# Multi-head self-attention layer followed by a pooled non-local attention layer

A Trainium2 kernel in raw Bass, and a series of changes to it. Each change is traced through the code, then its result is given.

For each batch and each group of four heads, `projection` computes q, k and v, splits q and k into fp16 high and low halves in `staged`, and has SP stack those halves into `KS`, `QS2` and `q_dram`. `attention` then walks 8 query chunks of 32 key tiles: PE writes scores, ACT applies Exp three units at a time into `P`, a ring of 24 units (6 tiles), and PE multiplies the tiles with `V`. The row sums are shared: DVE adds 24 tiles of each chunk into `acc`, DMAs issued by gpsimd gather the other 8 into `accD`, and PE reduces both with `ones` in `sums_of_dma` and `sums_of_acc`. Engines are ordered by semaphores only: `slot_free` guards ring reuse, `s_o_free` and `s_l_free` guard the two PSUM banks behind `both`, and `s_sum` tells DVE and gpsimd that the sums have been taken.

## The inputs

The reference program's inputs, by name, type and shape:

~~~text
x: float32 [2, 256, 64, 64]
L0_conv_w_qkv: float32 [768, 256]
L0_conv_w_proj: float32 [256, 256]
L1_conv_g_w: float32 [256, 256]
L1_conv_g_b: float32 [256]
L1_conv_theta_w: float32 [64, 64]
L1_conv_theta_b: float32 [64]
L1_conv_phi_w: float32 [64, 192]
L1_conv_phi_b: float32 [64]
L1_conv_W_w: float32 [256, 256]
L1_conv_W_b: float32 [256]
L1_conv_bn_gamma: float32 [256]
L1_conv_bn_beta: float32 [256]
L1_conv_bn_mean: float32 [256]
L1_conv_bn_var: float32 [256]
~~~

## The kernel

This version passes the check below. Parts that the changes do not touch are left out, as marked.

~~~python
from collections import namedtuple
from contextlib import ExitStack
import concourse.bass as bass
from concourse import mybir
ALU = mybir.AluOpType
ACT = mybir.ActivationFunctionType
AX = mybir.AxisListType
F32 = mybir.dt.float32
F16 = mybir.dt.float16
BF16 = mybir.dt.bfloat16
I32 = mybir.dt.int32
B, C, H, W = 2, 256, 64, 64
N = H * W
CT = C // 128
HEADS, D = 8, 32
G = 4
NG = HEADS // G
CH = 512
NC = N // CH
JT = N // 128
CM = C // 4
M = N // 4
MT = M // 128
LP = G * CH // 128
EPS = 1e-5
QS = 16.0
MW = 1024.0
MW1 = 256.0
SCORE1 = 1.0 / (QS * QS)
PS = 1024.0
WS = 256.0
YS = 1.0 / (QS * WS)
LIMIT = 60.0
SCORE = 1.0 / (QS * QS * float(D) ** 0.5)
GROUP = 3
RING = 24
SUM_D = [2, 6, 9, 13, 16, 20, 23, 27]
SUM_V = [j for j in range(JT) if j not in SUM_D]
ADDS = len(SUM_V) - 1
UNITS = NC * JT * G
GROUPS = -(-UNITS // GROUP)
def group_size(k):
    return min(GROUP, UNITS - k * GROUP)
def exps_through(c, j):
    return ((c * JT + j) * G + G - 1) // GROUP + 1
def adds_through(j):
    return max(1, sum(1 for t in SUM_V if t <= j) - 1)
def halves_by(k):
    if k == GROUPS - 1:
        return 2 * NC * JT
    halves = min(k * GROUP // 2, 2 * (min((k + 1) * GROUP, UNITS) // G))
    return halves - (halves % (2 * JT) in (1, 2 * JT - 1))
BY_DMA = [3, 4, 5, 6]
BY_PE = [c for c in range(NC) if c not in BY_DMA]
BUFFERS = range(4)
SIDES = [("g", c, k) for c in range(NC) for k in range(CT)] + [("gt", m, 0) for m in range(MT)]
SIDES.insert(16, ("turn", 0, 0))
TURNED = SIDES.index(("turn", 0, 0))
FIRST = 3
SIDES_AT = [[] for _ in range(JT)]
for _s in range(FIRST, len(SIDES)):
    SIDES_AT[(_s - FIRST) * (JT - 1) // (len(SIDES) - FIRST)].append(_s)
assert SUM_V[:2] == [0, 1] and RING % GROUP == 0 and RING % G == 0
Part = namedtuple("Part", "tensor tensor_end scalar vector vector_end gpsimd sync sems signals")
KB = 1024
def conv_seq(nc, x, wqkv, wproj, gw, tw, pw, ww, vectors, biases, out, r_dram, r1_dram):
    x_v = x.rearrange("b (t p) n -> b p t n", p=128)
    out_v = out.rearrange("b (t p) n -> b p t n", p=128)
    with ExitStack() as root:
        used = {}
        def unique(name):
            used[name] = used.get(name, 0) + 1
            return name if used[name] == 1 else f"{name}_{used[name]}"
        def sb(ctx, name, shape, dt=F32):
            return ctx.enter_context(nc.sbuf_tensor(unique(name), shape, dt))
        def sem(ctx, name):
            return ctx.enter_context(nc.semaphore(unique(name)))
        scores6 = root.enter_context(nc.psum_tensor("scores6", [128, 6 * CH], F32))
        bank = [scores6[:, i * 3 * CH:(i + 1) * 3 * CH] for i in range(2)]
        psOL = root.enter_context(nc.psum_tensor("psOL", [128, 2 * CH], F32))
        psO, psL = psOL[:, 0:CH], psOL[:, CH:2 * CH]
        def slot(i):
            return scores6[:, (i % 6) * CH:(i % 6 + 1) * CH]
        wq = [sb(root, f"wq_{n}", [128, CT, 3 * C], F16) for n in ("hi", "lo")]
        wp_sb = sb(root, "wp_sb", [128, CT, C])
        cw = [sb(root, f"cw_{n}", [128, CT, CM + CM + C], F16) for n in ("hi", "lo")]
        col = sb(root, "col", [128, CT, 8])
        tb_sb = sb(root, "tb_sb", [CM, 2])
        sA = sb(root, "sA", [128, CT, 4])
        ident = sb(root, "ident", [128, 128])
        ones = sb(root, "ones", [128, D])
        spread = sb(root, "spread", [64, 128])
        X = sb(root, "X", [128, CT, N])
        O = sb(root, "O", [128, CT, N])
        heads = sb(root, "heads", [128, 128], BF16)
        worst = sb(root, "worst", [1, B * NG + 1])
        safe = sb(root, "safe", [1, 1], I32)
        L = sb(root, "L", [128, CH])
        Ls = sb(root, "Ls", [128, NG, NC, LP])
        bound = sb(root, "bound", [128, 4])
        arena = sb(root, "arena", [128, 32 * KB])
        def view(at, shape, dt=F32):
            size = 4 if dt == F32 else 2
            flat = arena[:, at // 4:(at + size * shape[0] * shape[1] * shape[2]) // 4]
            flat = flat if dt == F32 else flat.bitcast(dt)
            return flat.rearrange("p (a b c) -> p a b c", b=shape[1], c=shape[2])
        SECOND_AT = 48 * KB
        RING_AT = 56 * KB
        LATE = 82 * KB
        SUMS_AT = RING_AT + 2 * KB * RING
        KS = view(0, (1, G, N), F16)[:, 0]
        QS2 = [view(32 * KB + 4 * KB * k, (1, G, CH), F16)[:, 0] for k in range(2)]
        V = view(40 * KB, (1, JT, G * D))[:, 0]
        Xl = view(RING_AT, (1, CT, N), F16)[:, 0]
        sq = [view(RING_AT + 16 * KB + 2 * KB * k, (1, 2, CH), BF16)[:, 0] for k in range(2)]
        most = view(RING_AT + 20 * KB, (1, 2, CH), BF16)[:, 0]
        top = view(RING_AT + 22 * KB, (1, 1, CH), BF16)[:, 0, 0]
        staged = [view(RING_AT + 24 * KB + 4 * KB * k, (2, 2, CH), F16) for k in range(2)]
        Xh = view(RING_AT + 32 * KB, (1, CT, N), F16)[:, 0]
        P = view(RING_AT, (1, RING, CH))[:, 0]
        acc = [view(SUMS_AT + 8 * KB * k, (1, G, CH))[:, 0] for k in range(2)]
        accD = view(SUMS_AT + 16 * KB, (1, G, CH))[:, 0]
        wq32 = view(SUMS_AT, (1, CT, 3 * C))[:, 0]
        cw32 = view(SUMS_AT + 8 * KB, (1, CT, CM + CM + C))[:, 0]
        q_dram = nc.dram_tensor("q_parts", (2, 128, N), F16, kind="Internal").ap()
        tw_sb, pw_sb, gw_sb = cw32[:, 0, 0:CM], cw32[:, :, CM:2 * CM], cw32[:, :, 2 * CM:]
        s_wq = sem(root, "s_wq")
        s_wqs = sem(root, "s_wqs")
        s_w = sem(root, "s_w")
        s_zero = sem(root, "s_zero")
        s_sp = sem(root, "s_sp")
        s_id = sem(root, "s_id")
        s_hd = sem(root, "s_hd")
        s_cw = sem(root, "s_cw")
        s_sq0 = sem(root, "s_sq0")
        s_bn = sem(root, "s_bn")
        s_clean = sem(root, "s_clean")
        s_past = sem(root, "s_past")
        s_x = [sem(root, f"s_x{c}") for c in range(NC)]
        loads = [(wp_sb[:], wproj.rearrange("(t p) o -> p t o", p=128)),
                 (gw_sb, gw.rearrange("(t p) o -> p t o", p=128)),
                 (col[:, :, 0:6], vectors.rearrange("(t p) k -> p t k", p=128)),
# ... lines 143 to 145 left out
        LOADED = 16 * (len(loads) + len(small))
        SPREAD = 2 + 16 * 2 * G
        once = [s_wq, s_wqs, s_w, s_zero, s_sp, s_id, s_hd, s_cw, s_sq0, s_bn, s_clean, s_past] + s_x
        def load_x(sp, b, c):
            cs = slice(c * CH, (c + 1) * CH)
            sp.dma_start(X[:, :, cs], x_v[b, :, :, cs]).then_inc(s_x[c], 16)
        def end_phase(sems):
            with nc.Block() as block:
                @block.gpsimd
                def _(pool):
                    for s in sems[0::5]:
                        pool.sem_clear(s)
                @block.vector
                def _(dve):
                    for s in sems[1::5]:
                        dve.sem_clear(s)
                @block.scalar
                def _(act):
                    for s in sems[2::5]:
                        act.sem_clear(s)
                @block.tensor
                def _(pe):
                    for s in sems[3::5]:
                        pe.sem_clear(s)
                @block.sync
                def _(sp):
                    for s in sems[4::5]:
                        sp.sem_clear(s)
        def keep_busy(bank, times):
            for _ in range(times):
                nc.tensor.matmul(bank, wq[0][:, 0, 0:128], wq[0][:, 0, 0:CH], start=True, stop=True)
# ... lines 177 to 191 left out
        def gpsimd_setup(pool):
            nc.gpsimd.memset(ident[:], 0.0).then_inc(s_id, 1)
            pool.wait_ge(s_id, 1)
            nc.gpsimd.affine_select(out=ident[:], in_=ident[:], compare_op=ALU.not_equal, fill=1.0,
                                    base=0, pattern=[[-1, 128]], channel_multiplier=1).then_inc(s_id, 1)
# ... lines 197 to 209 left out
        def scalar_setup(act):
            act.wait_ge(s_wq, 16)
            nc.scalar.activation(wq[0][:], wq32, ACT.Copy, scale=WS).then_inc(s_wqs, 1)
        def scalar_weights(act):
            act.wait_ge(s_w, LOADED)
            nc.scalar.activation(cw[0][:], cw32, ACT.Copy, scale=WS).then_inc(s_cw, 1)
        def scalar_deviation(act):
            act.wait_ge(s_bn, 2)
            nc.scalar.activation(sA[:, :, 0], sA[:, :, 1], ACT.Sqrt).then_inc(s_sq0, 1)
# ... lines 219 to 236 left out
        def projection(g):
# ... lines 238 to 246 left out
            s_st = [sem(root, f"s_stacked{k}_{g}") for k in range(2)]
            def stacked(c):
                return 16 * (1 + 6 * G + (1 + 3 * G) * (c // 2))
            def both_units(c):
                return scores6[:, 3 * c % 6 * CH:(3 * c % 6 + 2) * CH].rearrange("p (k n) -> p k n", n=CH)
# ... lines 252 to 286 left out
            def scalar(act, loaded, room, q_free):
                def high(c):
                    cs = slice(c * CH, (c + 1) * CH)
                    if loaded:
                        act.wait_ge(s_x[c], loaded)
                    nc.scalar.activation(Xh[:, :, cs], X[:, :, cs], ACT.Copy, scale=QS).then_inc(s_xh, 1)
# ... lines 293 to 295 left out
                for c in range(NC):
# ... lines 297 to 301 left out
                    if c >= 2:
                        act.wait_ge(s_st[c % 2], stacked(c - 2))
                    nc.scalar.activation(staged[c % 2][:, :, 0, :], both_units(c), ACT.Copy, scale=1.0 / WS
                                         ).then_inc(s_hi, 1)
                    if c >= 2:
                        act.wait_ge(s_nx, max(1, c - 2))
                    act.wait_ge(s_hi, c + 1)
                    nc.scalar.activation(sq[c % 2], staged[c % 2][:, :, 0, :], ACT.Square).then_inc(s_sq, 1)
                    act.wait_ge(s_vm, c + 1)
                    nc.scalar.activation(V[:, 4 * c:4 * c + 4, :].rearrange("p j n -> p (j n)"), slot(3 * c + 2),
                                         ACT.Copy, scale=1.0 / (QS * WS)).then_inc(s_ve, 1)
            def vector(dve, between):
                def largest(c):
                    dve.wait_ge(s_sq, c + 1)
                    if c >= 2:
                        dve.wait_ge(s_nx, c - 1)
                    nc.vector.tensor_tensor(most, most if c >= 2 else sq[0], sq[c % 2], ALU.max).then_inc(s_nx, 1)
                def low(c):
                    cs = slice(c * CH, (c + 1) * CH)
                    dve.wait_ge(s_xh, c + 1)
                    nc.vector.scalar_tensor_tensor(out=Xl[:, :, cs], in0=X[:, :, cs], scalar=QS, in1=Xh[:, :, cs],
                                                   op0=ALU.mult, op1=ALU.subtract).then_inc(s_xl, 1)
# ... lines 324 to 326 left out
                for c in range(NC):
                    if c + 1 < NC:
                        low(c + 1)
                    dve.wait_ge(s_hi, c + 1)
                    nc.vector.scalar_tensor_tensor(out=staged[c % 2][:, :, 1, :], in0=both_units(c), scalar=1.0 / WS,
                                                   in1=staged[c % 2][:, :, 0, :], op0=ALU.mult, op1=ALU.subtract
                                                   ).then_inc(s_ev, 1)
                    if c >= 2:
                        largest(c - 1)
                largest(NC - 1)
                dve.wait_ge(s_nx, NC - 1)
                nc.vector.tensor_tensor(top, most[:, 0, :], most[:, 1, :], ALU.max).then_inc(s_nx, 1)
            def sync(sp):
                for c in range(NC):
                    cs = slice(c * CH, (c + 1) * CH)
                    sp.wait_ge(s_ev, c + 1)
                    for h in range(G):
                        heads_rows = slice(h * D, (h + 1) * D)
                        for r, part in enumerate((0, 0, 1)):
                            sp.dma_start(KS[r * D:(r + 1) * D, h, cs], staged[c % 2][heads_rows, 1, part, :]
                                         ).then_inc(s_st[c % 2], 16)
                        if c < 2:
                            for r, part in enumerate((0, 1, 0)):
                                sp.dma_start(QS2[c][r * D:(r + 1) * D, h, :], staged[c][heads_rows, 0, part, :]
                                             ).then_inc(s_st[c], 16)
                    sp.dma_start(q_dram[:, :, cs].rearrange("s p n -> p s n"), staged[c % 2][:, 0, :, :]
                                 ).then_inc(s_st[c % 2], 16)
            sems = [s_mm, s_ev, s_hi, s_xh, s_xl, s_sq, s_nx, s_vm, s_ve] + s_st
            signals = dict(ev=s_ev, ve=s_ve, nx=s_nx, st=s_st, stacked=stacked)
            return Part(tensor, None, scalar, vector, None, None, sync, sems, signals)
        def attention(g, ready_for, ahead):
            s_ev, s_ve, s_nx, s_st, stacked = (ready_for.signals[n] for n in ("ev", "ve", "nx", "st", "stacked"))
            s_dma = [sem(root, f"s_dma{k}_{g}") for k in range(2)]
            s_ready = sem(root, f"s_ready_{g}")
# ... lines 361 to 373 left out
            def both(c):
                return (psO, psL)[c % 2]
            def sums_of_acc(pe, c):
                pe.wait_ge(s_add, (c + 1) * ADDS)
                for h in range(G):
                    last = nc.tensor.matmul(both(c)[h * D:(h + 1) * D, :], ones[:], acc[c % 2][:, h, :],
                                            start=False, stop=True)
                last.then_inc(s_sum, 1)
            def sums_of_dma(pe, c):
                pe.wait_ge(s_o_free, c + 1)
                for k in range(2):
                    pe.wait_ge(s_dma[k], 16 * len(SUM_D) * (c + 1))
                for h in range(G):
                    last = nc.tensor.matmul(both(c)[h * D:(h + 1) * D, :], ones[:], accD[:, h, :],
                                            start=True, stop=False)
                last.then_inc(s_sum, 1)
            def tensor(pe, free):
                def scores(k):
                    for i in range(group_size(k)):
                        n, h = divmod(k * GROUP + i, G)
                        c, j = divmod(n, JT)
                        if h == 0 and c == 0 and j % 4 == 0:
                            pe.wait_ge(s_st[j // 4 % 2], stacked(j // 4))
                        if h == 0 and j == 0 and c == 1:
                            pe.wait_ge(s_st[1], stacked(1))
                        if h == 0 and j == 0 and c >= 2:
                            pe.wait_ge(s_q[c % 2], 48 * (c // 2))
                        for m in range(4):
# ... lines 402 to 405 left out
                def values(n, lo, hi):
                    c, j = divmod(n, JT)
                    if j == 0 and lo == 0 and c >= 2:
                        pe.wait_ge(s_l_free, c - 1)
                    if j == 0 and lo == 0 and c == 1:
                        pe.wait_ge(s_b, 3)
                    r = n * G % RING
# ... lines 413 to 415 left out
                    if hi == CH:
                        last.then_inc(s_pv, 1)
                if free:
                    pe.wait_ge(*free)
                keep_busy(guard, 7)
                pe.wait_ge(s_ev, NC - 1)
                pe.wait_ge(s_ve, NC - 1)
                scores(0)
                keep_busy(guard, 3)
                pe.wait_ge(s_ev, NC)
                pe.wait_ge(s_ve, NC)
                scores(1)
                for k in range(GROUPS):
                    pe.wait_ge(s_exp, k + 1)
                    if k + 2 < GROUPS:
                        scores(k + 2)
                    if k == 0:
                        pe.wait_ge(s_nx, NC)
                        nc.tensor.matmul(guard, heads[:], top, start=True, stop=True).then_inc(s_tr, 1)
                    if k == 2:
                        pe.wait_ge(s_b, 2)
                        pe.wait_ge(s_id, 2)
                        nc.tensor.transpose(guard[0:1, 0:128], bound[:, 2:3], ident[:, :]).then_inc(s_tr, 1)
                    for c in range(NC - 1):
                        if k == exps_through(c, JT - 1) + 3:
                            sums_of_dma(pe, c)
                        if k == exps_through(c, JT - 1) + 6:
                            sums_of_acc(pe, c)
                    at, end = halves_by(k - 1) if k else 0, halves_by(k)
                    while at < end:
                        n, odd = divmod(at, 2)
                        if odd or at + 1 == end:
                            values(n, odd * CH // 2, (odd + 1) * CH // 2)
                            at += 1
                        else:
                            values(n, 0, CH)
                            at += 2
            def tensor_end(pe):
                sums_of_dma(pe, NC - 1)
                sums_of_acc(pe, NC - 1)
            def slot_free(act, m):
                c, j = divmod(m, JT)
                act.wait_ge(s_pv, m + 1)
                if j in SUM_D:
                    for k in range(2):
                        act.wait_ge(s_dma[k], 16 * (c * len(SUM_D) + SUM_D.index(j) + 1))
                else:
                    act.wait_ge(s_add, c * ADDS + adds_through(j))
            def room(act):
                for m in range(NC * JT - RING // G, NC * JT - RING // G + 2):
                    slot_free(act, m)
            def scalar(act):
                for k in range(GROUPS):
                    u, size = k * GROUP, group_size(k)
                    act.wait_ge(s_ready, k + 1)
                    if u == 6:
                        act.wait_ge(s_nx, NC)
                    if u == 12:
                        for c in (NC - 2, NC - 1):
                            act.wait_ge(s_st[c % 2], stacked(c))
                    for m in range(u, u + size):
                        if m % G == 0 and m >= RING:
                            slot_free(act, (m - RING) // G)
                    nc.scalar.activation(P[:, u % RING:u % RING + size, :],
                                         bank[k % 2][:, 0:size * CH].rearrange("p (u n) -> p u n", n=CH),
                                         ACT.Exp, scale=SCORE).then_inc(s_exp, 1)
            def output_out(dve, c):
                dve.wait_ge(s_pv, (c + 1) * JT)
                nc.vector.tensor_copy(O[:, g, c * CH:(c + 1) * CH], both(c)).then_inc(s_o_free, 1)
            def sums_out(dve, c):
                dve.wait_ge(s_sum, (c + 1) * 2)
                if c:
                    dve.wait_ge(s_out, 16 * c)
                elif ahead:
                    dve.wait_ge(ahead.signals["out"], 16 * NC)
                nc.vector.tensor_copy(L[:], both(c)).then_inc(s_l_free, 1)
            def vector(dve, at, room):
                dve.wait_ge(s_tr, 1)
                nc.vector.tensor_reduce(bound[:, 0:1], guard, AX.X, ALU.max).then_inc(s_b, 1)
                dve.wait_ge(s_b, 1)
                nc.vector.tensor_tensor(bound[:, 2:3], bound[:, 0:1], bound[:, 0:1], ALU.mult).then_inc(s_b, 1)
                dve.wait_ge(s_tr, 2)
                nc.vector.tensor_reduce(worst[:, at:at + 1], guard[0:1, 0:128], AX.X, ALU.max).then_inc(s_b, 1)
                if room:
                    dve.wait_ge(*room)
                for c in range(NC):
                    for n in range(ADDS):
                        if n == 5 and c:
                            sums_out(dve, c - 1)
                        j = SUM_V[n + 1]
                        dve.wait_ge(s_exp, exps_through(c, j))
                        r = (c * JT + j) * G % RING
                        new = acc[c % 2]
                        if n == 0:
                            r0 = (c * JT + SUM_V[0]) * G % RING
                            old = P[:, r0:r0 + G, :]
                        else:
                            dve.wait_ge(s_add, c * ADDS + n)
                            old = new
                        if j == JT - 1:
                            nc.vector.tensor_tensor(new[:, 0:2, :], old[:, 0:2, :], P[:, r:r + 2, :], ALU.add)
                            output_out(dve, c)
                            nc.vector.tensor_tensor(new[:, 2:G, :], old[:, 2:G, :], P[:, r + 2:r + G, :], ALU.add
                                                    ).then_inc(s_add, 1)
                        else:
                            nc.vector.tensor_tensor(new, old, P[:, r:r + G, :], ALU.add).then_inc(s_add, 1)
                        if n == ADDS // 2 and c:
                            dve.wait_ge(s_out, 16 * c)
                            nc.vector.reciprocal(Ls[:, g, c - 1:c, :], Ls[:, g, c - 1:c, :]).then_inc(s_inv, 1)
            def vector_end(dve):
                sums_out(dve, NC - 1)
            def gpsimd(pool, clean):
                for c in range(NC):
                    if c == 2 and clean:
                        pool.wait_ge(s_out, 16)
                        clean(pool)
                    for i, j in enumerate(SUM_D):
                        for k in range(2):
                            r = (c * JT + j) * G % RING + 2 * k
                            src = P[:, r:r + 2, :].rearrange("p h n -> p (h n)")
                            dst = accD[:, 2 * k:2 * k + 2, :].rearrange("p h n -> p (h n)")
                            pool.wait_ge(s_exp, exps_through(c, j))
                            if i == 0:
                                if c:
                                    pool.wait_ge(s_sum, c * 2 - 1)
                                elif ahead:
                                    pool.wait_ge(ahead.signals["sum"], NC * 2 - 1)
                                nc.gpsimd.dma_start(dst, src).then_inc(s_dma[k], 16)
                            else:
# ... lines 545 to 549 left out
            def sync(sp, b, following=None):
                for c in range(NC):
                    if c == NC - 1:
                        sp.wait_ge(s_r, 16 * (NC - 1))
                    if c == NC - 1 and following:
                        sp.wait_ge(s_ready, GROUPS)
                        following(sp)
                    sp.wait_ge(s_l_free, c + 1)
                    sp.dma_start(Ls[:, g, c:c + 1, :], L[0:128:D, :]).then_inc(s_out, 16)
                    if c + 2 < NC:
                        cs = slice((c + 2) * CH, (c + 3) * CH)
                        sp.wait_ge(s_ready, exps_through(c, JT - 1))
                        sp.wait_ge(s_st[c % 2], stacked(c + 2))
                        for r, part in enumerate((0, 1, 0)):
                            sp.dma_start(QS2[c % 2][r * D:(r + 1) * D, :, :],
                                         q_dram[part, :, cs].rearrange("(h d) n -> d h n", d=D)
                                         ).then_inc(s_q[c % 2], 16)
                    if c < NC - 1:
                        sp.wait_ge(s_inv, c + 1)
                        sp.dma_start(r_dram[b, g * G:(g + 1) * G, c * CH:(c + 1) * CH], Ls[:, g, c:c + 1, :]
                                     ).then_inc(s_r, 16)
            sems = [s_ready, s_exp, s_pv, s_add, s_sum, s_o_free, s_l_free, s_out, s_inv, s_r, s_b, s_tr] + s_dma + s_q
            signals = dict(out=s_out, sum=s_sum, ready=s_ready, exp=s_exp, l_free=s_l_free, r=s_r, room=room)
            return Part(tensor, tensor_end, scalar, vector, vector_end, gpsimd, sync, sems, signals)
        def second_layer(behind, homes):
            R1 = view(0, (1, 1, N))[:, 0, 0]
            Rr = R1[0:64, :]
            Yh = view(16 * KB, (1, CT, N), F16)[:, 0]
            Yl = view(32 * KB, (1, CT, N), F16)[:, 0]
            Ph = view(16 * KB, (2, MT, CH), F16)
            Pl = view(32 * KB, (2, MT, CH), F16)
            P32 = O[:].rearrange("p t (m n) -> p t m n", n=CH)
            junk = view(SECOND_AT, (1, 2, M))[:, 0]
# ... lines 583 to 588 left out
            sumT = view(SECOND_AT + 28 * KB, (1, 1, 128))[0:JT, 0, 0]
            m16T = view(SECOND_AT + 28 * KB + 512, (1, 2, 128), F16)[0:JT // 2, 0]
            mx = view(SECOND_AT + 29 * KB, (1, 1, JT))[:, 0, 0]
            l1 = view(SECOND_AT + 29 * KB + 128, (1, 1, JT))[:, 0, 0]
            stat = view(SECOND_AT + 29 * KB + 256, (1, 2, JT))[:, 0]
            m16 = view(SECOND_AT + 29 * KB + 512, (1, 1, JT), F16)[:, 0, 0]
            TA = view(LATE, (1, 1, N), F16)[:, 0, 0]
            TB = view(LATE + 8 * KB, (1, 1, N), F16)[:, 0, 0]
            PA = view(LATE + 16 * KB, (1, 1, M), F16)[:, 0, 0]
            PB = view(LATE + 18 * KB, (1, 1, M), F16)[:, 0, 0]
            GTh = view(LATE + 20 * KB, (1, MT, C), F16)[:, 0]
            GTl = view(LATE + 24 * KB, (1, MT, C), F16)[:, 0]
            z = view(LATE + 28 * KB, (1, 2, CH))[:, 0]
            res = view(LATE + 32 * KB, (1, 2, CH))[:, 0]
# ... lines 603 to 645 left out
            ROWS = [0, 1, NC - 1, NC]
            q = CH // 4
            SZ = [3, 3, 2]
            NE = len(SZ)
            HALF = JT // 2
            def rows_of(c):
                return 0 if c < ROWS[1] else 1 if c < ROWS[2] else 2
            def two_banks(i):
                k = (i + 1) % 3
                return scores6[:, k * 2 * CH:(k + 1) * 2 * CH]
            def spread_to(c):
                return psOL if c else scores6[:, 4 * CH:6 * CH]
            def side_bank(s):
                return (psO, psL)[s % 2]
            def gpsimd(pool, b, clean):
                if b is not None:
                    pool.wait_ge(behind.signals["sum"], NC * 2)
                nc.gpsimd.memset(TB[CM:128, :].bitcast(F32), 0.0).then_inc(s_pad, 1)
                nc.gpsimd.memset(PB[CM:128, :].bitcast(F32), 0.0).then_inc(s_pad, 1)
# ... lines 665 to 679 left out
            def tensor(pe, b, between):
                def broadcast(c):
# ... lines 682 to 684 left out
                    if c == 1 and between:
                        pe.wait_ge(behind.signals["l_free"], NC)
                    for g in range(NG):
                        rows = slice(32 * g, 32 * g + G)
                        last = nc.tensor.matmul(spread_to(c)[:, g * CH:(g + 1) * CH], spread[rows, :],
                                                Rr[rows, c * CH:(c + 1) * CH], start=True, stop=True)
                    last.then_inc(s_bc, 1)
                def project(c, t):
                    u = CT * c + t
                    pe.wait_ge(s_norm, c + 1)
# ... lines 695 to 735 left out
                if between:
                    pe.wait_ge(behind.signals["exp"], GROUPS)
                broadcast(0)
                if between:
# ... lines 740 to 827 left out
                def high(u):
                    c, t = divmod(u, CT)
                    act.wait_ge(s_ev, u + 1)
                    nc.scalar.activation(Yh[:, t, c * CH:(c + 1) * CH], X[:, t, c * CH:(c + 1) * CH],
                                         ACT.Copy, scale=QS).then_inc(s_yh, 1)
# ... lines 833 to 838 left out
                def theta_high(c):
                    act.wait_ge(s_th, c + 1)
                    for rows in (TA, TB):
                        nc.scalar.activation(rows[0:CM, c * CH:(c + 1) * CH], th[:, c % 2, :], ACT.Copy,
                                             scale=QS).then_inc(s_hi, 1)
# ... lines 844 to 932 left out
                def largest(dst, src):
                    return nc.vector.tensor_reduce(
                        dst.rearrange("p (a b) -> p a b", b=W // 2),
                        src.rearrange("p (a u b v) -> p a b u v", u=2, v=2, b=W // 2), AX.XY, ALU.max)
                def phi_pool(c):
                    dve.wait_ge(s_tp, c + 1)
                    largest(keys[:, c % 2, :], slot(4 + c % 2)[CM:128, :]).then_inc(s_pool, 1)
                def phi(c):
                    dve.wait_ge(s_pool, c + 1)
                    nc.vector.tensor_scalar(ph[:, c * q:(c + 1) * q], keys[:, c % 2, :], YS, tb_sb[:, 1:2],
                                            ALU.mult, ALU.add).then_inc(s_ph, 1)
# ... lines 944 to 1045 left out
            def vector_end(dve):
                results(dve, NC - 1)
# ... lines 1048 to 1053 left out
            def sync(sp, b, dram, following):
                def rows(k):
                    cs = slice(ROWS[k] * CH, ROWS[k + 1] * CH)
                    for g in range(NG):
                        sp.dma_start(Rr[32 * g:32 * g + G, cs], r_dram[dram, g * G:(g + 1) * G, cs]).then_inc(s_rc[k], 16)
                if b is not None:
                    sp.wait_ge(behind.signals["l_free"], NC)
                for n in BUFFERS:
                    spread_rows(sp, dram, n)
                sp.wait_ge(s_rec, 1)
                for g in range(NG):
                    sp.dma_start(r_dram[dram, g * G:(g + 1) * G, N - CH:N], Ls[:, g, NC - 1, :]).then_inc(s_back, 16)
                sp.wait_ge(s_back, 16 * NG)
                rows(2)
                for n in range(len(BUFFERS), len(BY_DMA)):
                    sp.wait_ge(s_norm, BY_DMA[n - len(BUFFERS)] + 1)
                    spread_rows(sp, dram, n)
                sp.dma_start(ww_sb, ww.rearrange("(t p) o -> p t o", p=128)).then_inc(s_ww, 16)
                sp.wait_ge(s_ww, 16)
                sp.wait_ge(s_free, TURNED + 1)
                sp.dma_start(TB[CM:CM + 1, 0:N // 2], m16T[:, 0, :]).then_inc(s_row, 16)
                sp.wait_ge(s_t, 1)
                sp.dma_start(TB[CM:CM + 1, N // 2:N], m16T[:, 1, :]).then_inc(s_row, 16)
                sp.wait_ge(s_t, 2)
                sp.dma_start(r1_dram[dram, 0:1, :].rearrange("a (i n) -> (a i) n", n=128), sumT).then_inc(s_r1, 16)
                sp.wait_ge(s_r1, 16)
                sp.dma_start(R1, r1_dram[dram, 0:1, :].broadcast_to([128, N])).then_inc(s_r1, 16)
                sp.wait_ge(s_row, 32)
                for c in range(NC):
                    for t in range(CT):
                        sp.wait_ge(s_res, c * 2 + t + 1)
                        sp.dma_start(out_v[dram, :, t, c * CH:(c + 1) * CH], res[:, t, :]).then_inc(s_st, 16)
                    if following is not None:
                        load_x(sp, following, c)
                sp.wait_ge(s_st, 16 * (CT * NC + 1))
            def rows_ahead(sp, dram):
                for k in range(2):
                    cs = slice(ROWS[k] * CH, ROWS[k + 1] * CH)
                    for g in range(NG):
                        sp.dma_start(Rr[32 * g:32 * g + G, cs], r_dram[dram, g * G:(g + 1) * G, cs]).then_inc(s_rc[k], 16)
# ... lines 1094 to 1096 left out
            signals = dict(rows=rows_ahead, yf=s_yf, st=s_st)
            return Part(tensor, None, scalar, vector, vector_end, gpsimd, sync, sems, signals)
        project = [projection(g) for g in range(NG)]
        attend = []
        for g in range(NG):
            attend.append(attention(g, project[g], attend[-1] if attend else None))
        layer1 = second_layer(attend[-1], [a.signals["out"] for a in attend])
        first_sems = [s for p in project + attend for s in p.sems]
        def clean_first(pool):
            for s in first_sems:
                pool.sem_clear(s)
            pool.sem_inc(s_clean, 1)
        def clean_second(pool):
            for s in layer1.sems:
                pool.sem_clear(s)
            pool.sem_inc(s_clean, 1)
        CLEAN = 2
        with nc.Block() as block:
            @block.tensor
            def _(pe):
                pe.wait_ge(s_hd, 2)
                pe.wait_ge(s_wqs, 2)
                for b in range(B):
                    if b:
                        pe.wait_ge(s_clean, CLEAN * b - 1)
                        pe.sem_inc(s_past, 1)
                    project[0].tensor(pe, None)
                    attend[0].tensor(pe, (layer1.signals["yf"], CT * NC + 2) if b else None)
                    project[1].tensor(pe, attend[0].tensor_end)
                    attend[1].tensor(pe, (attend[0].signals["l_free"], NC))
                    if b:
                        pe.wait_ge(s_clean, CLEAN * b)
# ... lines 1129 to 1131 left out
            def _(act):
                scalar_setup(act)
                for b in range(B):
                    if b:
                        act.wait_ge(s_clean, CLEAN * b - 1)
                        act.sem_inc(s_past, 1)
                    project[0].scalar(act, 16 * (b + 1), None, (layer1.signals["yf"], CT * NC + 2) if b else None)
                    if b == 0:
                        scalar_weights(act)
                    attend[0].scalar(act)
                    project[1].scalar(act, None, attend[0].signals["room"], None)
                    attend[1].scalar(act)
                    if b:
# ... lines 1145 to 1148 left out
            def _(dve):
                vector_setup(dve)
                for b in range(B):
                    if b:
                        dve.wait_ge(s_clean, CLEAN * b - 1)
                        dve.sem_inc(s_past, 1)
                    project[0].vector(dve, layer1.vector_end if b else None)
                    if b == 0:
                        vector_weights(dve)
                    attend[0].vector(dve, NG * b, (layer1.signals["st"], 16 * (CT * NC + 1)) if b else None)
                    project[1].vector(dve, attend[0].vector_end)
                    attend[1].vector(dve, NG * b + 1, None)
                    if b:
# ... lines 1162 to 1166 left out
                dve.wait_ge(s_bn, 8)
                nc.vector.tensor_scalar(safe[:], worst[:, B * NG:B * NG + 1], (LIMIT / SCORE) ** 2, None, ALU.is_le
                                        ).then_inc(s_bn, 1)
                dve.wait_ge(s_bn, 9)
# ... lines 1171 to 1178 left out
            def _(sp):
                sync_setup(sp)
                for b in range(B):
                    if b:
                        sp.wait_ge(s_clean, CLEAN * b - 1)
                        sp.sem_inc(s_past, 1)
                    project[0].sync(sp)
                    attend[0].sync(sp, b)
                    if b:
                        sp.wait_ge(s_clean, CLEAN * b)
                        sp.sem_inc(s_past, 1)
                    project[1].sync(sp)
                    attend[1].sync(sp, b, lambda sp: layer1.signals["rows"](sp, b))
                    layer1.sync(sp, b, b, b + 1 if b + 1 < B else None)
        end_phase(once + first_sems + layer1.sems)
        def general(b):
            with ExitStack():
                for g in range(NG):
                    with nc.Block() as block:
                        @block.tensor
                        def _(pe):
                            project[g].tensor(pe, None)
                        @block.scalar
                        def _(act):
                            project[g].scalar(act, 16 if g == 0 else None, None, None)
                        @block.vector
                        def _(dve):
                            project[g].vector(dve, None)
                        @block.sync
                        def _(sp):
                            if g == 0:
                                for c in range(NC):
                                    load_x(sp, b, c)
                            project[g].sync(sp)
                            for c in (NC - 2, NC - 1):
                                sp.wait_ge(project[g].signals["st"][c % 2], project[g].signals["stacked"](c))
                    end_phase(project[g].sems + s_x)
                    with ExitStack() as c2:
                        Qst = view(RING_AT, (1, 1, N), F16)[:, 0, 0]
                        Kst = view(RING_AT + 8 * KB, (1, 1, N), F16)[:, 0, 0]
                        Pg = view(RING_AT + 16 * KB, (1, 2, CH))[:, 0]
                        rec = view(RING_AT + 20 * KB, (1, 1, CH))[:, 0, 0]
                        mp = view(RING_AT + 22 * KB, (1, JT, 2))[:, 0]
                        mcol = view(RING_AT + 23 * KB, (1, 1, JT))[:, 0, 0]
                        mrow = view(RING_AT + 23 * KB + 128, (1, 1, 128), F16)[0:JT, 0, 0]
                        one = view(RING_AT + 23 * KB + 512, (1, 1, JT))[:, 0, 0]
                        s_st = sem(c2, "s_gst")
                        s_set = sem(c2, "s_gset")
                        s_s = sem(c2, "s_gs")
                        s_m = sem(c2, "s_gm")
                        s_t = sem(c2, "s_gt")
                        s_p = sem(c2, "s_gp")
                        s_o = sem(c2, "s_go")
                        s_rec = sem(c2, "s_grec")
                        for h in range(G):
                            rows = slice(h * D, (h + 1) * D)
                            with nc.Block() as block:
                                @block.gpsimd
                                def _(pool):
                                    pool.sem_inc(s_m, 1)
# ... lines 1239 to 1269 left out
                                def _(act):
                                    act.wait_ge(s_t, 2)
                                    nc.scalar.mul(mrow[:, :], psL[0:JT, 0:128], -1.0 / MW).then_inc(s_t, 1)
# ... lines 1273 to 1286 left out
                                def _(pool):
                                    pool.sem_inc(s_t, 2)
                                    pool.sem_inc(s_p, 2)
# ... lines 1290 to 1324 left out
                with nc.Block() as block:
                    @block.tensor
                    def _(pe):
                        layer1.tensor(pe, None, None)
                    @block.scalar
                    def _(act):
                        layer1.scalar(act, None)
                    @block.vector
                    def _(dve):
                        layer1.vector(dve, None, None)
                        layer1.vector_end(dve)
                    @block.gpsimd
                    def _(pool):
                        layer1.gpsimd(pool, None, None)
                    @block.sync
                    def _(sp):
                        layer1.signals["rows"](sp, b)
                        for n in range(NG):
                            sp.dma_start(Ls[:, n, NC - 1, :], L[0:128:D, :]).then_inc(attend[n].signals["out"], 16)
                        layer1.sync(sp, None, b, None)
                end_phase(layer1.sems + [a.signals["out"] for a in attend])
# ... lines 1346 to 1349 left out
def kernel(**inputs):
# ... lines 1351 to 1353 left out
    from concourse.bass_utils import run_bass_kernel_spmd as _run
    def stacked(*names):
        return _np.stack([_np.asarray(inputs[f"L1_conv_{name}"]) for name in names], axis=1)
    weights = [_np.asarray(inputs[name]).T for name in (
# ... lines 1358 to 1362 left out
    for name, a in zip(("x", "w_qkv", "w_proj", "g_w", "theta_w", "phi_w", "W_w", "vectors", "biases"), laid_out):
        a = _np.ascontiguousarray(a)
        arrays[f"in_{name}"] = a
        args.append(nc.dram_tensor(f"in_{name}", a.shape, _mybir.dt.from_np(a.dtype), kind="ExternalInput").ap())
    args.append(nc.dram_tensor("out", (B, C, N), _mybir.dt.float32, kind="ExternalOutput").ap())
    args.append(nc.dram_tensor("att_inv", (B, HEADS, N), _mybir.dt.float32, kind="Internal").ap())
    args.append(nc.dram_tensor("pool_inv", (B, 1, N), _mybir.dt.float32, kind="Internal").ap())
# ... lines 1370 to 1373 left out
~~~

## The check

Each version is built for the chip and then run in the instruction-level simulator with its race detector on. The run must end, and the outputs must be finite and agree with the reference within bounds. A version can fail by a data race (a PSUM bank conflict among them), a semaphore race, a deadlock, NaN or inf, wrong values, a read of memory that it has not written, or a refusal by the build. The simulator fills memory that was never written with NaN and refuses most reads of bytes that still belong to an earlier tile.

## Change 1, to the kernel above

~~~diff
--- before.py
+++ after.py
@@ -437,9 +437,9 @@
                         pe.wait_ge(s_id, 2)
                         nc.tensor.transpose(guard[0:1, 0:128], bound[:, 2:3], ident[:, :]).then_inc(s_tr, 1)
                     for c in range(NC - 1):
+                        if k == exps_through(c, JT - 1) + 2:
+                            sums_of_dma(pe, c)
                         if k == exps_through(c, JT - 1) + 3:
-                            sums_of_dma(pe, c)
-                        if k == exps_through(c, JT - 1) + 6:
                             sums_of_acc(pe, c)
                     at, end = halves_by(k - 1) if k else 0, halves_by(k)
                     while at < end:
@@ -500,7 +500,7 @@
                     dve.wait_ge(*room)
                 for c in range(NC):
                     for n in range(ADDS):
-                        if n == 5 and c:
+                        if n == 1 and c:
                             sums_out(dve, c - 1)
                         j = SUM_V[n + 1]
                         dve.wait_ge(s_exp, exps_through(c, j))
~~~

The change issues `sums_of_dma` and `sums_of_acc` 2 and 3 groups past each chunk's end, and has `vector` call `sums_out` at `n == 1` instead of `n == 5`. Two things are to be checked: whether the `s_sum` count awaited at `n == 1` is reached without later DVE adds, and whether `s_o_free`, `s_dma` and `s_add` reach the counts PE awaits at its new positions.

Write E for `exps_through(c, JT - 1)`, 43 for chunk 0. `sums_of_dma` and `sums_of_acc` each add 1 to `s_sum`, so the 2c that `sums_out(dve, c - 1)` awaits is complete once PE passes group E + 3 of chunk c - 1. For chunk 0 that is group 46, units 138 to 140. Unit 140 makes ACT call `slot_free` for tile (140 - 24) / 4 = 29, still chunk 0. Over all chunks the tile needed is never past 32c + 29, so no add of the next chunk is involved.

`s_o_free` follows `output_out`, which awaits `s_pv` at 32(c + 1). `halves_by(43)` is 64, so PE issues chunk 0's last value tile at group 43, two groups before `sums_of_dma`; chunks 1 to 6 also end at their own E. The `s_dma` target needs the eight `SUM_D` tiles, the last j = 27, at 38 exps for chunk 0. `s_add` at 23(c + 1) is chunk c's final add, which needs E exps; the `s_sum` wait that DVE passed earlier in chunk c concerned chunk c - 1. Every count arrives from work already issued.

Verdict: it passes the check.

Result: the version passed the check.

## Change 2, to the kernel above

This one passes the check and is taken as given; some later changes start from it.

~~~diff
--- before.py
+++ after.py
@@ -53,6 +53,7 @@
 BY_DMA = [3, 4, 5, 6]
 BY_PE = [c for c in range(NC) if c not in BY_DMA]
 BUFFERS = range(4)
+TERMS = [(0, 0), (0, 1), (1, 0)]
 SIDES = [("g", c, k) for c in range(NC) for k in range(CT)] + [("gt", m, 0) for m in range(MT)]
 SIDES.insert(16, ("turn", 0, 0))
 TURNED = SIDES.index(("turn", 0, 0))
@@ -500,7 +501,7 @@
                     dve.wait_ge(*room)
                 for c in range(NC):
                     for n in range(ADDS):
-                        if n == 5 and c:
+                        if n == 1 and c:
                             sums_out(dve, c - 1)
                         j = SUM_V[n + 1]
                         dve.wait_ge(s_exp, exps_through(c, j))
@@ -1210,8 +1211,6 @@
                                 for c in range(NC):
                                     load_x(sp, b, c)
                             project[g].sync(sp)
-                            for c in (NC - 2, NC - 1):
-                                sp.wait_ge(project[g].signals["st"][c % 2], project[g].signals["stacked"](c))
                     end_phase(project[g].sems + s_x)
                     with ExitStack() as c2:
                         Qst = view(RING_AT, (1, 1, N), F16)[:, 0, 0]
~~~

## Change 3, on top of change 1

~~~diff
--- before.py
+++ after.py
@@ -437,9 +437,9 @@
                         pe.wait_ge(s_id, 2)
                         nc.tensor.transpose(guard[0:1, 0:128], bound[:, 2:3], ident[:, :]).then_inc(s_tr, 1)
                     for c in range(NC - 1):
-                        if k == exps_through(c, JT - 1) + 2:
+                        if k == exps_through(c, JT - 1) + 3:
                             sums_of_dma(pe, c)
-                        if k == exps_through(c, JT - 1) + 3:
+                        if k == exps_through(c, JT - 1) + 6:
                             sums_of_acc(pe, c)
                     at, end = halves_by(k - 1) if k else 0, halves_by(k)
                     while at < end:
~~~

The change puts `sums_of_dma` and `sums_of_acc` back to 3 and 6 groups past each chunk's end, while `sums_out` stays at `n == 1`. Two things are to be checked: whether the exps PE awaits before `sums_of_acc` need only ring slots that DVE's adds up to `n == 0` release, and whether gpsimd's next writes to `accD` still follow the `s_sum` increment of `sums_of_dma`.

Write E for `exps_through(c, JT - 1)`, 43 for chunk 0. PE reaches `sums_of_acc` at group E + 6 after `pe.wait_ge(s_exp, k + 1)`: group 49, units 147 to 149. Unit 148 calls `slot_free` for m = (148 - 24) / 4 = 31, which needs `s_pv` at 32 and `s_add` at `adds_through(31)` = 23. For chunk 6 it is group 305, unit 916, tile 223 = 6 * 32 + 31. The last tile needed is always chunk c's own, and its values go out at group E (`halves_by(43)` is 64). DVE stands at 23(c + 1) + 1 adds when it waits at `n == 1`, so it holds nothing back.

gpsimd awaits `s_sum` at c * 2 - 1 before the `i == 0` DMA overwrites `accD`. Each chunk adds 2, with `sums_of_dma` first, and the Trainium skill's TensorE page says matmuls complete in program order. The odd count is therefore the last `accD` matmul of chunk c - 1. Holding tile 2 of chunk 1 until then first blocks tile 8, unit 160, beyond unit 149.

Verdict: it passes the check.

Result: the version passed the check.

## Change 4, on top of change 2

~~~diff
--- before.py
+++ after.py
@@ -113,10 +113,10 @@
         QS2 = [view(32 * KB + 4 * KB * k, (1, G, CH), F16)[:, 0] for k in range(2)]
         V = view(40 * KB, (1, JT, G * D))[:, 0]
         Xl = view(RING_AT, (1, CT, N), F16)[:, 0]
-        sq = [view(RING_AT + 16 * KB + 2 * KB * k, (1, 2, CH), BF16)[:, 0] for k in range(2)]
-        most = view(RING_AT + 20 * KB, (1, 2, CH), BF16)[:, 0]
-        top = view(RING_AT + 22 * KB, (1, 1, CH), BF16)[:, 0, 0]
-        staged = [view(RING_AT + 24 * KB + 4 * KB * k, (2, 2, CH), F16) for k in range(2)]
+        staged = [view(RING_AT + 16 * KB + 4 * KB * k, (2, 2, CH), F16) for k in range(2)]
+        sq = [view(RING_AT + 24 * KB + 2 * KB * k, (1, 2, CH), BF16)[:, 0] for k in range(2)]
+        most = view(RING_AT + 28 * KB, (1, 2, CH), BF16)[:, 0]
+        top = view(RING_AT + 30 * KB, (1, 1, CH), BF16)[:, 0, 0]
         Xh = view(RING_AT + 32 * KB, (1, CT, N), F16)[:, 0]
         P = view(RING_AT, (1, RING, CH))[:, 0]
         acc = [view(SUMS_AT + 8 * KB * k, (1, G, CH))[:, 0] for k in range(2)]
@@ -438,9 +438,9 @@
                         pe.wait_ge(s_id, 2)
                         nc.tensor.transpose(guard[0:1, 0:128], bound[:, 2:3], ident[:, :]).then_inc(s_tr, 1)
                     for c in range(NC - 1):
+                        if k == exps_through(c, JT - 1) + 2:
+                            sums_of_dma(pe, c)
                         if k == exps_through(c, JT - 1) + 3:
-                            sums_of_dma(pe, c)
-                        if k == exps_through(c, JT - 1) + 6:
                             sums_of_acc(pe, c)
                     at, end = halves_by(k - 1) if k else 0, halves_by(k)
                     while at < end:
~~~

The change places `staged` at `RING_AT + 16 * KB`, with `sq`, `most` and `top` after it, and moves `sums_of_dma` and `sums_of_acc` to 2 and 3 groups past each chunk's end. Two things are to be checked: whether the DMAs reading `staged` finish before Exp writes the `P` units over it, and whether the moved calls' waits can be met without PE's later work.

Unit u of `P` starts at `RING_AT` + 2u KB, so unit 8 now covers the first 2 KB of `staged[0]`, the q halves `staged[0][:, 0]`. For chunk 6, SP issues 12 DMAs into `KS` and one into `q_dram` from `staged[0]`: 13 * 16 = 208 increments, which take `s_st[0]` from `stacked(4)` = 816 to `stacked(6)` = 1024. The `q_dram` DMA reads exactly those q halves.

Exp group 2, at `u == 6`, writes units 6 to 8. ACT's highest wait on `s_st[0]` by then is `stacked(c - 2)` at c = 6 in projection's `scalar`, 816. The `s_nx` wait at `u == 6` counts DVE instructions only, and PE's scores up to group 2 waited just for `stacked(0)` = 400. The wait for 1024 stands at `u == 12`, two groups later. Nothing orders chunk 6's `q_dram` read before unit 8 is written.

The moved calls hold: chunk 0's values end at group 43, before groups 45 and 46, and Exp group 46 needs freed tiles only up to 29. The fault is the unordered overwrite of `staged[0]`.

Verdict: it fails with a data race.

Result: the version failed with a data race.

~~~text
RaceCondition: Single-core race (core 0)
WRITE(arena) without proper synchronization with prior op READ(arena) that updates s_stacked0_0 to 1024, but this WRITE only waited on s_stacked0_0 >= 816. The prior op is SDMA packets on HWDGE queue of SP (qSPDynamicHW) engines 0,1,2,3,4,5,6,7,8,9,10,11,12,13,14,15 (#138 on engine 0).
Prior Instruction I-39709 :  SP DMACopy out=[dt.float16@q_parts_set+3072:[[4096, 128], [524288, 2], [1, 512]]] in=[dt.float16@arena_set+36864:[[65536, 128], [512, 2], [1, 512]]] queue=qSPDynamicHW mode=Copy oob_is_err=True cce_op=AluOpType.bypass single_packet=False ant_dge_precooked=True  update:S[s_stacked0_0]+=16
[cut]
~~~

## Change 5, on top of change 2

~~~diff
--- before.py
+++ after.py
@@ -438,9 +438,9 @@
                         pe.wait_ge(s_id, 2)
                         nc.tensor.transpose(guard[0:1, 0:128], bound[:, 2:3], ident[:, :]).then_inc(s_tr, 1)
                     for c in range(NC - 1):
+                        if k == exps_through(c, JT - 1) + 2:
+                            sums_of_dma(pe, c)
                         if k == exps_through(c, JT - 1) + 3:
-                            sums_of_dma(pe, c)
-                        if k == exps_through(c, JT - 1) + 6:
                             sums_of_acc(pe, c)
                     at, end = halves_by(k - 1) if k else 0, halves_by(k)
                     while at < end:
@@ -469,8 +469,6 @@
                 for k in range(GROUPS):
                     u, size = k * GROUP, group_size(k)
                     act.wait_ge(s_ready, k + 1)
-                    if u == 6:
-                        act.wait_ge(s_nx, NC)
                     if u == 12:
                         for c in (NC - 2, NC - 1):
                             act.wait_ge(s_st[c % 2], stacked(c))
~~~

The change moves `sums_of_dma` and `sums_of_acc` to 2 and 3 groups past each chunk's end, and removes the `s_nx` wait at `u == 6` from attention's `scalar`. Two things are to be checked: whether the moved calls' waits can be met without PE's later work, and whether all reads of `sq`, `most` and `top` are ordered before Exp writes `P` units 8 to 11.

Chunk 0's calls now sit at groups 45 and 46. `halves_by(43)` is 64, so `s_pv` can reach 32 and `output_out` can raise `s_o_free` before them. Exp group 46, units 138 to 140, needs slots only up to tile (140 - 24) / 4 = 29, so DVE's stop at `n == 1` of chunk 1 blocks nothing. The moved waits can be met.

Unit 8 of `P` lies at `RING_AT + 16 * KB`, which is `sq[0]`, and Exp group 2 (units 6 to 8) writes it. `largest(6)` reads `sq[0]` and makes the sixth `s_nx` increment, since `largest(1)` makes the first. ACT's last remaining wait on `s_nx` before that Exp is `max(1, c - 2)` at c = 7, so 5.

PE adds too little: `scores(2)` is issued at k == 0 after `s_ev` at 8, but before `pe.wait_ge(s_nx, NC)`. DVE raises the eighth `s_ev` just before it issues `largest(6)`. Only `scores(3)` onwards, units 9 to 11, follow the full count. Exp can overwrite `sq[0]` while `largest(6)` still reads it, which is a data race.

Verdict: it fails with a data race.

Result: the version failed with a data race.

~~~text
RaceCondition: Single-core race (core 0)
WRITE(arena) without proper synchronization with prior op READ(arena) which is DVE instruction #32, but this WRITE is only synchronized with DVE instructions through #31.
Prior Instruction I-34054 : DVE TensorTensor wait:S[s_nx_0]>=5 out=[dt.bfloat16@arena_set+38912:[[65536, 128], [1, 1024]]] in=[dt.bfloat16@arena_set+38912:[[65536, 128], [1, 1024]], dt.bfloat16@arena_set+36864:[[65536, 128], [1, 1024]]] op=AluOpType.max  update:S[s_nx_0]++1
Current Instruction I-28250 : ACT Activation wait:S[s_ready_0]>=3 out=[dt.float32@arena_set+17408:[[32768, 128], [1, 1536]]] in=[dt.float32@scores6_set:[[3072, 128], [1, 1536]], 0, 0.0006905339660024878, 0] func=ActivationFunctionType.Exp  update:S[s_exp_0]++1
~~~
